# Stationary operands of the frame-mean and feed-forward matmuls widened from 117 to 128 columns, with zeroed padding

A Trainium2 kernel in raw Bass, reviewed for correctness before it was run.

## The reference

~~~python
import numpy as np
import jax
import jax.numpy as jnp
def _softmax(x, axis=-1):
    return jax.nn.softmax(x, axis=axis)
def _gelu(x):
    return jax.nn.gelu(x, approximate=True)
def _silu(x):
    return jax.nn.silu(x)
def _sigmoid(x):
    return jax.nn.sigmoid(x)
def _layernorm(x, axis=-1, eps=1e-05):
    m = jnp.mean(x, axis=axis, keepdims=True)
    v = jnp.var(x, axis=axis, keepdims=True)
    return (x - m) / jnp.sqrt(v + eps)
def _scatter_add(tgt, idx, src, axis=0):
    return tgt.at[idx].add(src)
def _segment_sum(src, seg, n):
    return jax.ops.segment_sum(src, seg, n)
kernel_name = 'mk_audio_tower_d1_tok_aud1d1024_r4_dce14c'
def setup_inputs(seed: int=0):
    np.random.seed(seed)
    _w = jnp.asarray
    def _rec_inputs():
        import jax
        import jax.numpy as jnp
        _rk = jax.random.key(seed)
        x = -0.000392918 + 0.999932 * jax.random.normal(jax.random.fold_in(_rk, 1), (16, 120000), jnp.float32)
        return x
    x = _rec_inputs()
    def _L0_tok_setup():
        import jax, jax.numpy as jnp
        import numpy as np
        FRAME_SIZE = 256
        HOP_LENGTH = 64
        HIDDEN_DIM = 256
        BATCH = 32
        SIGNAL_LEN = 131072
        key = jax.random.key(seed)
        k1, k2 = jax.random.split(key)
        audio = jax.random.normal(k1, (BATCH, SIGNAL_LEN), dtype=jnp.float32)
        W = jax.random.normal(k2, (FRAME_SIZE, HIDDEN_DIM), dtype=jnp.float32) * 0.02
        b = jnp.zeros((HIDDEN_DIM,), dtype=jnp.float32)
        return {'audio': audio, 'W': W, 'b': b}
    _L0_tok_all = _L0_tok_setup()
    _L0_tok_in = {k: v for k, v in _L0_tok_all.items() if k in ('W', 'b')}
    del _L0_tok_all
    def _L0_attn_setup():
        import jax, jax.numpy as jnp
        import numpy as np
        B, T, D, H = (8, 1024, 256, 8)
        def _block_linear(x, w, b):
            Bx, Tx, Dx = x.shape
            h, bw = (w.shape[0], w.shape[1])
            xb = x.reshape(Bx, Tx, h, bw)
            y = jnp.einsum('bthi,hij->bthj', xb, w) + b
            return y.reshape(Bx, Tx, Dx)
        def _rglru(x, a_param, ig_w, ig_b, ag_w, ag_b, sqrt_fn):
            gate_x = jax.nn.sigmoid(_block_linear(x, ig_w, ig_b))
            gate_a = jax.nn.sigmoid(_block_linear(x, ag_w, ag_b))
            log_a = -8.0 * gate_a * jax.nn.softplus(a_param)
            a = jnp.exp(log_a)
            a2 = jnp.exp(2.0 * log_a)
            multiplier = sqrt_fn(jnp.maximum(1.0 - a2, 1e-07))
            normed_x = x * gate_x * multiplier
            p = jnp.cumprod(a, axis=1)
            p_prefix = jnp.concatenate([jnp.ones_like(p[:, :1]), p[:, :-1]], axis=1)
            p_prefix = jnp.maximum(p_prefix, 1e-07)
            S = jnp.cumsum(normed_x / p_prefix, axis=1)
            h = p_prefix * S
            return (h, h[:, -1, :])
        def _reference_tuple_inner(x, segment_pos, a_param, ig_w, ig_b, ag_w, ag_b):
            y, last_h = _rglru(x, a_param, ig_w, ig_b, ag_w, ag_b, jnp.sqrt)
            return (y, last_h)
        key = jax.random.key(seed)
        k0, k1, k2, k3 = jax.random.split(key, 4)
        bw = D // H
        std = (1.0 / bw) ** 0.5
        x = jax.random.normal(k0, (B, T, D), dtype=jnp.float32)
        segment_pos = jnp.tile(jnp.arange(T, dtype=jnp.int32)[None, :], (B, 1))
        ig_w = jax.random.normal(k1, (H, bw, bw), dtype=jnp.float32) * std
        ig_b = jnp.zeros((H, bw), dtype=jnp.float32)
        ag_w = jax.random.normal(k2, (H, bw, bw), dtype=jnp.float32) * std
        ag_b = jnp.zeros((H, bw), dtype=jnp.float32)
        eps = 1e-08
        u = jax.random.uniform(k3, (D,), minval=0.9 ** 2 + eps, maxval=0.999 ** 2 + eps)
        a_param = jnp.log(jnp.exp(-0.5 * jnp.log(u)) - 1.0).astype(jnp.float32)
        return dict(x=x, segment_pos=segment_pos, a_param=a_param, ig_w=ig_w, ig_b=ig_b, ag_w=ag_w, ag_b=ag_b)
    _L0_attn_all = _L0_attn_setup()
    _L0_attn_in = {k: v for k, v in _L0_attn_all.items() if k in ('segment_pos', 'a_param', 'ig_w', 'ig_b', 'ag_w', 'ag_b')}
    del _L0_attn_all
    def _L0_ffn_setup():
        import jax, jax.numpy as jnp
        import numpy as np
        BLOCK = 32
        BETA = 4.0
        RANGE_SCALE = 0.5
        FP4_MAX = 6.0
        TINY = 1e-30
        def _fp4_round(a):
            e = jnp.clip(jnp.floor(jnp.log2(jnp.maximum(a, TINY))), 0.0, 2.0)
            step = jnp.exp2(e - 1.0)
            return jnp.round(a / step) * step
        def mxfp4_pseudo_quant(x, delta, block_size=BLOCK, beta=BETA, range_scale=RANGE_SCALE):
            shp = x.shape
            xb = x.reshape(-1, block_size)
            amax = jnp.max(jnp.abs(xb), axis=-1, keepdims=True)
            e = jnp.floor(jnp.log2(jnp.maximum(amax, TINY)))
            scale = jnp.where(amax > 0, jnp.exp2(e - 2.0), 1.0)
            d = range_scale * jnp.tanh(beta * delta)
            scale = scale * jnp.exp2(d)
            xs = xb / scale
            q = jnp.sign(xs) * _fp4_round(jnp.clip(jnp.abs(xs), 0.0, FP4_MAX))
            y = scale * (xs + jax.lax.stop_gradient(q - xs))
            return y.reshape(shp)
        key = jax.random.key(seed)
        ks = jax.random.split(key, 5)
        B, S, D_IN, D_OUT = (4, 2048, 256, 256)
        x = jax.random.normal(ks[0], (B, S, D_IN), dtype=jnp.float32)
        weight = jax.random.normal(ks[1], (D_OUT, D_IN), dtype=jnp.float32) * 0.02
        bias = jax.random.normal(ks[2], (D_OUT,), dtype=jnp.float32) * 0.02
        delta_w = jax.random.normal(ks[3], (D_OUT, D_IN // BLOCK), dtype=jnp.float32) * 0.01
        delta_act = jax.random.normal(ks[4], (1,), dtype=jnp.float32) * 0.01
        return {'x': x, 'weight': weight, 'bias': bias, 'delta_w': delta_w, 'delta_act': delta_act}
    _L0_ffn_all = _L0_ffn_setup()
    _L0_ffn_in = {k: v for k, v in _L0_ffn_all.items() if k in ('weight', 'bias', 'delta_w', 'delta_act')}
    del _L0_ffn_all
    return {'x': x, 'L0_tok_W': _L0_tok_in['W'], 'L0_tok_b': _L0_tok_in['b'], 'L0_attn_segment_pos': _L0_attn_in['segment_pos'], 'L0_attn_a_param': _L0_attn_in['a_param'], 'L0_attn_ig_w': _L0_attn_in['ig_w'], 'L0_attn_ig_b': _L0_attn_in['ig_b'], 'L0_attn_ag_w': _L0_attn_in['ag_w'], 'L0_attn_ag_b': _L0_attn_in['ag_b'], 'L0_ffn_weight': _L0_ffn_in['weight'], 'L0_ffn_bias': _L0_ffn_in['bias'], 'L0_ffn_delta_w': _L0_ffn_in['delta_w'], 'L0_ffn_delta_act': _L0_ffn_in['delta_act']}
def reference(x, L0_tok_W, L0_tok_b, L0_attn_segment_pos, L0_attn_a_param, L0_attn_ig_w, L0_attn_ig_b, L0_attn_ag_w, L0_attn_ag_b, L0_ffn_weight, L0_ffn_bias, L0_ffn_delta_w, L0_ffn_delta_act):
    import jax
    import jax.numpy as jnp
    def _L0_tok_ref(audio, W, b):
        import jax, jax.numpy as jnp
        import numpy as np
        FRAME_SIZE = 256
        HOP_LENGTH = 64
        HIDDEN_DIM = 256
        BATCH = 32
        SIGNAL_LEN = 131072
        signal_length = audio.shape[1]
        num_frames = (signal_length - FRAME_SIZE) // HOP_LENGTH + 1
        indices = jnp.arange(FRAME_SIZE)[None, :] + jnp.arange(num_frames)[:, None] * HOP_LENGTH
        frames = audio[:, indices]
        window = jnp.hanning(FRAME_SIZE).astype(audio.dtype)
        frames = frames * window[None, None, :]
        out = jnp.einsum('bnf,fh->bnh', frames, W) + b
        return out
    def _L0_attn_ref(x, segment_pos, a_param, ig_w, ig_b, ag_w, ag_b):
        import jax, jax.numpy as jnp
        import numpy as np
        B, T, D, H = (8, 1024, 256, 8)
        def _block_linear(x, w, b):
            Bx, Tx, Dx = x.shape
            h, bw = (w.shape[0], w.shape[1])
            xb = x.reshape(Bx, Tx, h, bw)
            y = jnp.einsum('bthi,hij->bthj', xb, w) + b
            return y.reshape(Bx, Tx, Dx)
        def _rglru(x, a_param, ig_w, ig_b, ag_w, ag_b, sqrt_fn):
            gate_x = jax.nn.sigmoid(_block_linear(x, ig_w, ig_b))
            gate_a = jax.nn.sigmoid(_block_linear(x, ag_w, ag_b))
            log_a = -8.0 * gate_a * jax.nn.softplus(a_param)
            a = jnp.exp(log_a)
            a2 = jnp.exp(2.0 * log_a)
            multiplier = sqrt_fn(jnp.maximum(1.0 - a2, 1e-07))
            normed_x = x * gate_x * multiplier
            p = jnp.cumprod(a, axis=1)
            p_prefix = jnp.concatenate([jnp.ones_like(p[:, :1]), p[:, :-1]], axis=1)
            p_prefix = jnp.maximum(p_prefix, 1e-07)
            S = jnp.cumsum(normed_x / p_prefix, axis=1)
            h = p_prefix * S
            return (h, h[:, -1, :])
        def _reference_tuple_inner(x, segment_pos, a_param, ig_w, ig_b, ag_w, ag_b):
            y, last_h = _rglru(x, a_param, ig_w, ig_b, ag_w, ag_b, jnp.sqrt)
            return (y, last_h)
        return _reference_tuple_inner(x, segment_pos, a_param, ig_w, ig_b, ag_w, ag_b)[0]
    def _L0_ffn_ref(x, weight, bias, delta_w, delta_act):
        import jax, jax.numpy as jnp
        import numpy as np
        BLOCK = 32
        BETA = 4.0
        RANGE_SCALE = 0.5
        FP4_MAX = 6.0
        TINY = 1e-30
        def _fp4_round(a):
            e = jnp.clip(jnp.floor(jnp.log2(jnp.maximum(a, TINY))), 0.0, 2.0)
            step = jnp.exp2(e - 1.0)
            return jnp.round(a / step) * step
        def mxfp4_pseudo_quant(x, delta, block_size=BLOCK, beta=BETA, range_scale=RANGE_SCALE):
            shp = x.shape
            xb = x.reshape(-1, block_size)
            amax = jnp.max(jnp.abs(xb), axis=-1, keepdims=True)
            e = jnp.floor(jnp.log2(jnp.maximum(amax, TINY)))
            scale = jnp.where(amax > 0, jnp.exp2(e - 2.0), 1.0)
            d = range_scale * jnp.tanh(beta * delta)
            scale = scale * jnp.exp2(d)
            xs = xb / scale
            q = jnp.sign(xs) * _fp4_round(jnp.clip(jnp.abs(xs), 0.0, FP4_MAX))
            y = scale * (xs + jax.lax.stop_gradient(q - xs))
            return y.reshape(shp)
        x_q = mxfp4_pseudo_quant(x, delta_act)
        w_q = mxfp4_pseudo_quant(weight, delta_w.reshape(-1, 1))
        return jnp.einsum('bsd,od->bso', x_q, w_q) + bias
    h = _L0_tok_ref(x, L0_tok_W, L0_tok_b)
    h = h + _L0_attn_ref(_layernorm(h, axis=-1), L0_attn_segment_pos, L0_attn_a_param, L0_attn_ig_w, L0_attn_ig_b, L0_attn_ag_w, L0_attn_ag_b)
    h = h + _L0_ffn_ref(_layernorm(h, axis=-1), L0_ffn_weight, L0_ffn_bias, L0_ffn_delta_w, L0_ffn_delta_act)
    return h
_drawn_inputs = setup_inputs
def setup_inputs(seed=0):
    import zlib
    import numpy as np
    out = dict(_drawn_inputs(seed))
    spreads = {'L0_tok_b': (0.0, 0.1), 'L0_attn_ig_b': (0.0, 0.1), 'L0_attn_ag_b': (0.0, 0.409)}
    factors = {'L0_ffn_weight': 21.737, 'L0_ffn_bias': 200.0, 'L0_ffn_delta_w': 200.0}
    for name, (base, spread) in spreads.items():
        noise = np.random.default_rng([zlib.crc32(name.encode()), seed]).standard_normal(out[name].shape)
        drawn = base * np.exp(spread * noise) if base else spread * noise
        out[name] = jnp.asarray(drawn.astype(out[name].dtype))
    for name, factor in factors.items():
        out[name] = (out[name] * factor).astype(out[name].dtype)
    return out
~~~

## The kernel before

This version passed the check below.

Parts that the change does not touch are left out, as marked.

~~~python
from contextlib import ExitStack
import concourse.bass as bass
from concourse import mybir
F32 = mybir.dt.float32
F32R = mybir.dt.float32r
BF16 = mybir.dt.bfloat16
I32 = mybir.dt.int32
ALU = mybir.AluOpType
ACT = mybir.ActivationFunctionType
AXIS = mybir.AxisListType
P = 128
FRAME, HOP, D = 256, 64, 256
HALVES = D // P
BATCH, SAMPLES = 16, 120000
FRAMES = (SAMPLES - FRAME) // HOP + 1
TILE = 117
TILES = 4
UNIT = TILE * TILES
UNITS = FRAMES // UNIT
ROWS = UNIT // 4 + 1
SPAN = 2 * ROWS
BLOCKS, BW = 8, 32
QB = D // BW
EPS = 1e-5
LN_1E7 = 16.118095650958319
SQRT_1EM7 = 3.1622776601683795e-4
LN2 = 0.6931471805599453
EXP_MASK = 0x7F800000
HALF_BIT = 0x00400000
TWO_22 = float(2 ** 22)
AUDIO, STATS, SPREAD = 0, 1, 1
TURN, ROUND, FFN, STORE = 8, 9, 10, 14
GATES = ((0, 4, 6), (6, 7, 11), (11, 12, 16), (16, 16, 16))
def behind(q, lag):
    return -((q - lag) // 4), (q - lag) % 4
RING = []
for _q in range(4):
    _first, _middle, _end = GATES[_q]
    _rows, _unit = behind(_q, STATS)
    RING.append(("stats", _unit, _rows))
    RING += [("gate", _n, 1) for _n in range(_first, _middle)]
    RING.append(("audio", _q, 0))
    RING += [("gate", _n, 1) for _n in range(_middle, _end)]
    RING += [("proj0", _q, 0), ("proj1", _q, 0), ("rstd", _unit, _rows)]
BANKS = 3
PER_BANK = len(RING) // BANKS
class Row:
    def __init__(self, half, parity):
        self.half, self.parity = half, parity
        self.fixed = isinstance(half, int)
    def back(self, n):
        t = self.parity - n
        return Row(self.half + (t // 2), t % 2)
    @property
    def v(self):
        return self.half * 2 + self.parity
    def runs(self, first, last):
        return not self.fixed or first <= self.v <= last
def ring_index(what, n):
    return next(i for i, entry in enumerate(RING) if entry[:2] == (what, n))
def bank_of(what, n):
    return ring_index(what, n) % BANKS
def bank_use(row, what, n):
    idx = ring_index(what, n)
    step = row.back(-RING[idx][2])
    def here(i, upto):
        return sum(1 for k, (_, _, back) in enumerate(RING[:upto])
                   if k % BANKS == idx % BANKS and 0 <= i - back < BATCH)
    if step.fixed:
        return sum(here(i, len(RING)) for i in range(step.v)) + here(step.v, idx + 1)
    return (step.v - 1) * PER_BANK + (here(0, len(RING)) + here(1, idx + 1))
def program(nc, x, tok_w, tok_b, a_param, ig_w, ig_b, ag_w, ag_b, ffn_w, ffn_b, delta_w, delta_act,
            hann, ident_d, out):
    ctx = ExitStack()
    with ctx:
        def sb(name, shape, dt=F32):
            return ctx.enter_context(nc.sbuf_tensor(name, shape, dt))
        def sem(name):
            return ctx.enter_context(nc.semaphore(name))
        raw = sb("raw", [ROWS, 2, 8, 192])
        audio_hi = sb("audio_hi", [P, 2, 2, SPAN], F32R)
        audio_lo = sb("audio_lo", [P, 2, 2, SPAN], F32R)
        resid = sb("resid", [P, 2, HALVES, FRAMES])
        normed = sb("normed", [P, 2, HALVES, FRAMES])
        squares = sb("squares", [P, HALVES, UNIT])
        gx = sb("gx", [P, HALVES, FRAMES])
        ga = sb("ga", [P, HALVES, FRAMES])
        cum = sb("cum", [P, HALVES, FRAMES + 2])
        ratio = sb("ratio", [P, HALVES, FRAMES])
        y2 = sb("y2", [TILE, TILES, D])
        scaled = sb("scaled", [TILE, TILES, D])
        magic = sb("magic", [TILE, TILES, D], BF16)
        shifted = sb("shifted", [TILE, TILES, D])
        rounded = sb("rounded", [TILE, TILES, D], BF16)
        quant = sb("quant", [TILE, TILES, D], BF16)
        quant_t = sb("quant_t", [P, HALVES, TILES, TILE + 1], F32R)
        out_sb = sb("out_sb", [TILE, 2, TILES, D])
        bn6 = sb("bn6", [TILE, TILES, 6])
        mv = sb("mv", [TILE, TILES, 2])
        var_eps = sb("var_eps", [TILE, TILES])
        rstd2 = sb("rstd2", [TILE, TILES])
        neg_mean = sb("neg_mean", [TILE, TILES])
        shift2 = sb("shift2", [TILE, TILES])
        amax = sb("amax", [TILE, TILES * QB])
        amax_c = sb("amax_c", [TILE, TILES * QB])
        pow2 = sb("pow2", [TILE, TILES * QB])
        inv_pow2 = sb("inv_pow2", [TILE, TILES * QB])
        inv_scale = sb("inv_scale", [TILE, TILES * QB])
        scale = sb("scale", [TILE, TILES * QB])
        var1 = sb("var1", [TILE, TILES])
        rstd1 = sb("rstd1", [TILE, TILES])
        diag = sb("diag", [TILE, TILES, TILE])
        mean_parts = sb("mean_parts", [TILE, 2, UNITS * TILES])
        mean_out = sb("mean_out", [TILE, 2, UNITS * TILES])
        w_hi = sb("w_hi", [P, 2, D], F32R)
        w_lo = sb("w_lo", [P, 2, D], F32R)
        wm_hl = sb("wm_hl", [P, 2, 2], F32R)
        wm_h0 = sb("wm_h0", [P, 2, 2], F32R)
        gate_w = sb("gate_w", [P, 2, HALVES, P])
        f_hi = sb("f_hi", [P, 2, D], F32R)
        f_lo = sb("f_lo", [P, 2, D], F32R)
        ident = sb("ident", [P, P])
        ident_bf = sb("ident_bf", [P, P], BF16)
        ones = sb("ones", [P, P])
        inv_d_col = sb("inv_d_col", [P, 1])
        ones_bf = sb("ones_bf", [3, TILE], BF16)
        bias3 = sb("bias3", [3, D], BF16)
        tok_bc = sb("tok_bc", [P, HALVES])
        gate_b = sb("gate_b", [P, 2, HALVES])
        neg8sp = sb("neg8sp", [P, HALVES])
        neg16sp = sb("neg16sp", [P, HALVES])
        cap = sb("cap", [P, HALVES])
        mean_b = sb("mean_b", [P, 1])
        inv_2d4 = sb("inv_2d4", [P, 1])
        act_2d = sb("act_2d", [P, 1])
        one_col = sb("one_col", [P, 1])
        eps_col = sb("eps_col", [P, 1])
        carrier = sb("carrier", [P, 1])
        minus_col = sb("minus_col", [P, 1])
        quarter_col = sb("quarter_col", [P, 1])
        minus_half = sb("minus_half", [P, TILES])
        tmp_small = sb("tmp_small", [P, 64])
        w_stage = gx[:, 0, 0:2 * D].rearrange("p (k d) -> p k d", k=2)
        fw = gx[:, 0, 2 * D:4 * D].rearrange("p (k d) -> p k d", k=2)
        fq = gx[:, 0, 4 * D:6 * D].rearrange("p (k d) -> p k d", k=2)
        fd = ga[:, 0, 0:16].rearrange("p (k b) -> p k b", k=2)
        fd2 = ga[:, 0, 16:32].rearrange("p (k b) -> p k b", k=2)
        fd3 = ga[:, 0, 32:48].rearrange("p (k b) -> p k b", k=2)
        fscale = ga[:, 0, 48:64]
        inv_d = ga[:, 0, 64:64 + P]
        fmagic = ga[:, 0, 256:256 + 2 * D].rearrange("p (k d) -> p k d", k=2)
        b_rows = ga[0:3, 1, 0:D]
        b_parts = magic[0:3, 0:3, :]
        def small(a, b):
            return tmp_small[:, a:b]
        work = [ctx.enter_context(nc.psum_tensor(f"work{n}", [P, 512], F32)) for n in range(BANKS)]
        hbank = ctx.enter_context(nc.psum_tensor("hbank", [P, 4, 512], F32))
        qbank = ctx.enter_context(nc.psum_tensor("qbank", [P, HALVES, TILES, P], BF16))
        consts_in = sem("consts_in")
# ... lines 160 to 163 left out
        pe_setup = sem("pe_setup")
        full = [sem(f"bank{n}_filled") for n in range(BANKS)]
        taken = [sem(f"bank{n}_taken") for n in range(BANKS)]
        raw_in = [sem("raw_in_even"), sem("raw_in_odd")]
        audio_hi_done = sem("audio_hi_done")
# ... lines 169 to 196 left out
        N_CONSTS = 11
        LAST = BATCH + 2
        LOOP_FROM, LOOP_TO = 4, BATCH
        def steps(eng, body, last=LAST):
            for i in range(LOOP_FROM):
                body(Row(i // 2, i % 2))
            with eng.Fori(LOOP_FROM // 2, LOOP_TO // 2, 1) as half:
                body(Row(half, 0))
                body(Row(half, 1))
            for i in range(LOOP_TO, last + 1):
                body(Row(i // 2, i % 2))
        def unit(step, q, lag):
# ... lines 209 to 219 left out
        def wait_taken(eng, row, what, n):
            wait(eng, taken[bank_of(what, n)], bank_use(row, what, n))
        def wait_full(eng, row, what, n):
            wait(eng, full[bank_of(what, n)], bank_use(row, what, n))
        @block.sync
        def _(sp):
            with nc.allow_non_contiguous_dma(reason="a few small vectors, once"):
# ... lines 227 to 238 left out
                for g, w in enumerate((ig_w, ag_w)):
                    for blk in range(BLOCKS):
                        at, k = BW * (blk % 4), blk // 4
                        sp.dma_start(gate_w[at:at + BW, g, k, at:at + BW], w[blk, :, :]).then_inc(gates_in, 16)
            def load(row):
                src = bass.AP(x.tensor, row.v * SAMPLES, [[P, ROWS], [P * (ROWS - 1), 8], [1, 192]])
# ... lines 245 to 262 left out
        def _(pe):
            mm = nc.tensor.matmul
            pe.wait_ge(consts_in, 16 * N_CONSTS)
            pe.wait_ge(dve_setup, 1)
            for k in range(HALVES):
                last = mm(work[0][:, 0:1], inv_d[:, :], small(2 + k, 3 + k), start=(k == 0), stop=(k == 1))
            last.then_inc(pe_setup, 1)
            pe.wait_ge(dve_setup, 2)
            for ki in range(2):
                for ko in range(2):
                    last = nc.tensor.transpose(hbank[:, ki, ko * P:(ko + 1) * P],
                                               fq[:, ko, ki * P:(ki + 1) * P], ident[:, :])
            last.then_inc(pe_setup, 1)
            pe.wait_ge(dve_setup, 3)
            pe.wait_ge(gates_in, 16 * 2 * BLOCKS)
            def fill(row, what, n):
                bank = bank_of(what, n)
                wait(pe, taken[bank], bank_use(row, what, n) - 1)
                return work[bank], full[bank]
            def turn_h2(row, q):
                wait(pe, h2_done, row.v * UNITS + q + 1)
                wait(pe, out_done, row.v * UNITS + q - 1)
                for t in range(TILES):
                    for k in range(HALVES):
                        last = mm(hbank[0:TILE, 2 * (q % 2) + t // 2, (t % 2) * D + k * P:(t % 2) * D + (k + 1) * P],
                                  resid[:, row.parity, k, q * UNIT + t * TILE:q * UNIT + (t + 1) * TILE],
                                  ident[:, :], is_transpose=True, start=(t % 2 == 0 and k == 0), stop=False,
                                  skip_group_check=True)
                last.then_inc(h2_turned, 1)
            def turn_quant(row, u):
                wait(pe, quant_done, row.v * UNITS + u + 1)
                wait(pe, quant_t_done, row.v * UNITS + u)
                for k in range(HALVES):
                    for t in range(TILES):
                        last = nc.tensor.transpose(qbank[:, k, t, 0:TILE], quant[:, t, k * P:(k + 1) * P],
                                                   ident_bf[0:TILE, 0:TILE])
                last.then_inc(quant_turned, 1)
            def feed_forward(row, u):
                wait(pe, quant_t_done, row.v * UNITS + u + 1)
                for t in range(TILES):
                    o = hbank[0:TILE, 2 * (u % 2) + t // 2, (t % 2) * D:(t % 2 + 1) * D]
                    mm(o, ones_bf[:, :], bias3[:, :], start=False, stop=False, skip_group_check=True)
                    for k in range(HALVES):
                        for w in (f_hi, f_lo):
                            last = mm(o, quant_t[:, k, t, 0:TILE], w[:, k, :], start=False,
                                      stop=(k == 1 and w is f_lo), skip_group_check=True)
                last.then_inc(ffn_done, 1)
            def audio(row, q):
                o, signal = fill(row, "audio", q)
                if q == 0:
                    wait(pe, raw_in[row.parity], 16 * (row.half + 1))
                for g in range(2):
                    for odd in range(2):
                        last = nc.tensor.transpose(o[:, g * SPAN + odd:(g + 1) * SPAN:2],
                                                   raw[:, row.parity, 2 * q + g, 64 * odd:64 * odd + P],
                                                   ident[0:ROWS, 0:ROWS])
                last.then_inc(signal, 1)
            def project(row, q):
                wait_taken(pe, row, "audio", q)
                for m in range(HALVES):
                    o, signal = fill(row, f"proj{m}", q)
                    parts = [(w, a) for w, a in ((w_hi, audio_hi), (w_hi, audio_lo), (w_lo, audio_hi))]
                    for n, (w, a) in enumerate(parts):
                        for k in range(2):
                            last = mm(o[:, 0:UNIT], w[:, k, m * P:(m + 1) * P],
                                      a[:, q % 2, :, 2 * k:2 * k + UNIT // 2],
                                      start=(n == 0 and k == 0), stop=(n == 2 and k == 1))
                    last.then_inc(signal, 1)
            def gates(row, first, end):
                for n in range(first, end):
                    k, u, g = n // 8, (n % 8) // 2, n % 2
                    if k == 0 and g == 0 and bank_of("rstd", u) != bank_of("gate", n):
                        wait_taken(pe, row, "rstd", u)
                    o, signal = fill(row, "gate", n)
                    mm(o[:, 0:UNIT], gate_w[:, g, k, :], normed[:, row.parity, k, u * UNIT:(u + 1) * UNIT],
                       start=True, stop=True).then_inc(signal, 1)
            def stats(row, q):
                wait_taken(pe, row, "proj1", q)
                o, signal = fill(row, "stats", q)
                for t in range(TILES):
                    for k in range(HALVES):
                        mm(o[0:TILE, t:t + 1], squares[:, k, t * TILE:(t + 1) * TILE], inv_d_col[:, :],
                           start=(k == 0), stop=(k == 1))
                for t in range(TILES):
                    for k in range(2):
                        for n, (a, w) in enumerate(((audio_hi, wm_hl), (audio_lo, wm_h0))):
                            at = (t % 2) * TILE + 2 * k
                            last = mm(o[0:TILE, P + 2 * t:P + 2 * t + 2],
                                      a[:, q % 2, t // 2, at:at + TILE], w[:, k, :],
                                      start=(k == 0 and n == 0), stop=(k == 1 and n == 1))
                last.then_inc(signal, 1)
            def spread_rstd(row, u):
                wait(pe, diag_done, row.v * UNITS + u + 1)
                o, signal = fill(row, "rstd", u)
                for t in range(TILES):
                    last = mm(o[:, t * TILE:(t + 1) * TILE], ones[0:TILE, :], diag[:, t, :],
                              start=True, stop=True)
                last.then_inc(signal, 1)
            def body(step):
                for q in range(UNITS):
                    now, before = unit(step, q, AUDIO), unit(step, q, STATS)
                    turn, done = unit(step, q, TURN), unit(step, q, FFN)
                    first, middle, end = GATES[q]
                    if done:
                        turn_quant(*done)
                    if before:
                        stats(*before)
                    if stage2(step):
                        gates(step.back(1), first, middle)
                    if now:
                        audio(*now)
                    if done:
                        feed_forward(*done)
                    if stage2(step):
                        gates(step.back(1), middle, end)
                    if turn:
                        turn_h2(*turn)
                    if now:
                        project(*now)
                    if before:
                        spread_rstd(*before)
            steps(pe, body)
        @block.scalar
        def _(act):
            f = nc.scalar.activation
            act.wait_ge(consts_in, 16 * N_CONSTS)
            f(small(8, 10), small(4, 6), ACT.Abs).then_inc(act_setup, 1)
            f(small(12, 13), small(6, 7), ACT.Tanh, scale=4.0).then_inc(act_setup, 1)
            f(fd2[:, :, :], fd[:, :, :], ACT.Tanh, scale=4.0).then_inc(act_setup, 1)
            act.wait_ge(act_setup, 3)
            f(small(10, 12), small(8, 10), ACT.Exp, scale=-1.0).then_inc(act_setup, 1)
            f(act_2d[:, :], small(12, 13), ACT.Exp, scale=0.5 * LN2).then_inc(act_setup, 1)
            f(small(13, 14), small(12, 13), ACT.Exp, scale=-0.5 * LN2).then_inc(act_setup, 1)
            f(fd3[:, :, :], fd2[:, :, :], ACT.Exp, scale=0.5 * LN2).then_inc(act_setup, 1)
            act.wait_ge(dve_setup, 1)
            f(small(16, 18), small(14, 16), ACT.Ln).then_inc(act_setup, 1)
            act.wait_ge(dve_setup, 3)
            def audio_split(row, q):
                wait_full(act, row, "audio", q)
                o = work[bank_of("audio", q)]
                f(audio_hi[:, q % 2, :, :], o[:, 0:2 * SPAN].rearrange("p (g s) -> p g s", g=2),
                  ACT.Copy).then_inc(audio_hi_done, 1)
            def centred(row, q):
                wait(act, h2_turned, (row.v - 2) * UNITS + q + 1)
                for k in range(HALVES):
                    wait_full(act, row, f"proj{k}", q)
                    bank = bank_of(f"proj{k}", q)
                    f(resid[:, row.parity, k, q * UNIT:(q + 1) * UNIT], work[bank][:, 0:UNIT], ACT.Identity,
                      bias=tok_bc[:, k:k + 1])
                    f(squares[:, k, :], work[bank][:, 0:UNIT], ACT.Square,
                      bias=tok_bc[:, k:k + 1]).then_inc(taken[bank], 1)
            def sigmoids(row, first, end):
                for n in range(first, end):
                    k, u, g = n // 8, (n % 8) // 2, n % 2
                    if n in (first, 8):
                        wait(act, rec_done, (row.v - 1) * HALVES + k + 1)
                    wait_full(act, row, "gate", n)
                    bank = bank_of("gate", n)
                    f((gx, ga)[g][:, k, u * UNIT:(u + 1) * UNIT], work[bank][:, 0:UNIT], ACT.Sigmoid,
                      bias=gate_b[:, g, k:k + 1]).then_inc(taken[bank], 1)
            def decay_squared(row, k):
                wait(act, cum_done, row.v * HALVES + k + 1)
                f(ga[:, k, :], ga[:, k, :], ACT.Exp, scale=neg16sp[:, k:k + 1]).then_inc(a2_done, 1)
            def decay_ratio(row, k):
                wait(act, diff_done, row.v * HALVES + k + 1)
                f(ratio[:, k, :], ratio[:, k, :], ACT.Exp, scale=neg8sp[:, k:k + 1]).then_inc(ratio_done, 1)
            def multiplier(row, k):
                wait(act, a2_done, row.v * HALVES + k + 1)
                f(ga[:, k, :], ga[:, k, :], ACT.Sqrt, bias=one_col[:, 0:1], scale=-1.0).then_inc(mult_done, 1)
            def normalise2(row, q):
                n = row.v * UNITS + q
                wait(act, shift2_done, n + 1)
                wait(act, scaled_done, n)
                for t in range(TILES):
                    last = f(y2[:, t, :], hbank[0:TILE, 2 * (q % 2) + t // 2, (t % 2) * D:(t % 2 + 1) * D],
                             ACT.Identity, bias=shift2[:, t:t + 1], scale=rstd2[:, t:t + 1])
                last.then_inc(y2_done, 1)
            def copy_quant(row, u):
                n = row.v * UNITS + u
                wait(act, quant_turned, n + 1)
                wait(act, ffn_done, n)
                f(quant_t[:, :, :, 0:TILE], qbank[:, :, :, 0:TILE], ACT.Copy).then_inc(quant_t_done, 1)
            def output(row, u):
                n = row.v * UNITS + u
# ... lines 447 to 449 left out
                for t in range(TILES):
                    at = u * TILES + t
                    last = f(out_sb[:, u % 2, t, :],
                             hbank[0:TILE, 2 * (u % 2) + t // 2, (t % 2) * D:(t % 2 + 1) * D],
                             ACT.Identity, bias=mean_out[:, row.parity, at:at + 1])
                last.then_inc(out_done, 1)
            def body(step):
                for q in range(UNITS):
# ... lines 458 to 469 left out
                        decay_ratio(row, 1)
                    if done:
                        output(*done)
                    if stage2(step):
                        sigmoids(row, middle, end)
                        if q == 2:
                            decay_squared(row, 0)
                        elif q == 3:
                            multiplier(row, 0)
                    if now:
                        centred(*now)
                    if turn:
                        normalise2(*turn)
                    if stage2(step) and q == 2:
                        decay_squared(row, 1)
            steps(act, body)
        @block.vector
        def _(dve):
            v = nc.vector
            count = [0]
            def link(instruction):
                count[0] += 1
                instruction.then_inc(dve_chain, 1)
                dve.wait_ge(dve_chain, count[0])
            v.memset(gate_w[:, :, :, :], 0.0).then_inc(gates_cleared, 1)
            v.memset(cum[:, :, 0:2], 0.0)
            v.memset(one_col[:, :], 1.0)
            v.memset(ones[:, :], 1.0)
            v.memset(inv_d_col[:, :], 1.0 / D)
            v.memset(eps_col[:, :], EPS)
            v.memset(minus_col[:, :], -1.0)
            v.memset(quarter_col[:, :], 0.25)
            v.memset(minus_half[:, :], -0.5)
            v.memset(ones_bf[:, :], 1.0)
            v.memset(wm_h0.bitcast(F32)[:, :, :], 0.0)
            link(v.memset(inv_d[:, :], 1.0 / D))
            dve.wait_ge(consts_in, 16 * N_CONSTS)
            v.tensor_copy(ident_bf[:, :], ident[:, :])
            dve.wait_ge(act_setup, 7)
            v.tensor_scalar(small(14, 16), small(10, 12), 1.0, None, ALU.add).then_inc(dve_setup, 1)
            for k in range(2):
                link(v.tensor_scalar(w_stage[:, k, :], w_stage[:, k, :], small(k, k + 1), None, ALU.mult))
                link(v.tensor_reduce(small(18 + k, 19 + k), w_stage[:, k, :], AXIS.X, ALU.add))
                link(v.tensor_scalar(small(20 + k, 21 + k), small(18 + k, 19 + k), 1.0 / D, None, ALU.mult))
                link(v.tensor_scalar(w_stage[:, k, :], w_stage[:, k, :], small(20 + k, 21 + k), None, ALU.subtract))
                link(v.tensor_copy(w_hi[:, k, :], w_stage[:, k, :]))
                link(v.tensor_tensor(w_lo[:, k, :], w_stage[:, k, :], w_hi[:, k, :].bitcast(F32), ALU.subtract))
                link(v.tensor_copy(wm_hl[:, k, 0:1], small(20 + k, 21 + k)))
                link(v.tensor_copy(wm_h0[:, k, 0:1], small(20 + k, 21 + k)))
                link(v.tensor_tensor(wm_hl[:, k, 1:2], small(20 + k, 21 + k), wm_hl[:, k, 0:1].bitcast(F32),
                                     ALU.subtract))
            dve.wait_ge(act_setup, 8)
            link(v.tensor_scalar(small(22, 24), small(14, 16), -1.0, 1e-30, ALU.add, ALU.max))
            link(v.reciprocal(small(24, 26), small(22, 24)))
            link(v.tensor_tensor(small(26, 28), small(24, 26), small(10, 12), ALU.mult))
            link(v.tensor_tensor(small(26, 28), small(26, 28), small(16, 18), ALU.mult))
            link(v.tensor_scalar(small(28, 30), small(10, 12), -0.5, 1.0, ALU.mult, ALU.add))
            link(v.tensor_tensor(small(28, 30), small(28, 30), small(10, 12), ALU.mult))
            link(v.tensor_tensor(small(26, 28), small(26, 28), small(28, 30), ALU.max))
            link(v.scalar_tensor_tensor(small(30, 32), small(4, 6), 0.0, small(26, 28), ALU.max, ALU.add))
            link(v.tensor_scalar(neg8sp[:, :], small(30, 32), -8.0, None, ALU.mult))
            link(v.tensor_scalar(neg16sp[:, :], small(30, 32), -16.0, None, ALU.mult))
            link(v.tensor_scalar(small(32, 34), small(30, 32), 8.0, 1e-30, ALU.mult, ALU.max))
            link(v.reciprocal(small(34, 36), small(32, 34)))
            link(v.tensor_scalar(cap[:, :], small(34, 36), LN_1E7, None, ALU.mult))
            link(v.tensor_scalar(inv_2d4[:, :], small(13, 14), 4.0, None, ALU.mult))
            dve.wait_ge(pe_setup, 1)
            link(v.tensor_copy(mean_b[:, :], work[0][:, 0:1]))
            link(v.tensor_scalar(tok_bc[:, :], small(2, 4), mean_b[:, 0:1], None, ALU.subtract))
            fblocks = fw.rearrange("p k (b c) -> p (k b) c", c=BW)
            link(v.tensor_reduce(small(36, 52), fblocks, AXIS.X, ALU.max, apply_absolute_value=True))
# ... lines 541 to 548 left out
            qblocks = fq.rearrange("p k (b c) -> p (k b) c", c=BW)
            link(v.tensor_tensor(fblocks, fblocks, per_block(small(36, 52), 2 * QB), ALU.mult))
            link(v.tensor_scalar(fmagic.bitcast(I32), fw.bitcast(I32), EXP_MASK, HALF_BIT, ALU.bitwise_and,
                                 ALU.bitwise_or))
            link(v.tensor_scalar(fmagic, fmagic, 1.5, TWO_22, ALU.max, ALU.mult))
            link(v.tensor_tensor(fq[:, :, :], fw[:, :, :], fmagic[:, :, :], ALU.add))
            link(v.tensor_tensor(fq[:, :, :], fq[:, :, :], fmagic[:, :, :], ALU.subtract))
            link(v.tensor_scalar(fq[:, :, :], fq[:, :, :], 6.0, -6.0, ALU.min, ALU.max))
            link(v.tensor_scalar(fscale[:, :], fscale[:, :], act_2d[:, 0:1], None, ALU.mult))
            v.tensor_tensor(qblocks, qblocks, per_block(fscale[:, :], 2 * QB), ALU.mult).then_inc(dve_setup, 1)
            link(v.tensor_copy(b_parts[:, 0, :], b_rows[:, :]))
            link(v.tensor_tensor(b_rows[:, :], b_rows[:, :], b_parts[:, 0, :], ALU.subtract))
            link(v.tensor_copy(b_parts[:, 1, :], b_rows[:, :]))
            link(v.tensor_tensor(b_rows[:, :], b_rows[:, :], b_parts[:, 1, :], ALU.subtract))
            link(v.tensor_copy(b_parts[:, 2, :], b_rows[:, :]))
            link(v.tensor_scalar(bias3[:, :], b_parts[:, 0, :], ident[0:3, 0:1], None, ALU.mult))
            for n in (1, 2):
                link(v.scalar_tensor_tensor(bias3[:, :], b_parts[:, n, :], ident[0:3, n:n + 1], bias3[:, :],
                                            ALU.mult, ALU.add))
            dve.wait_ge(pe_setup, 2)
            link(v.tensor_copy(f_hi[:, :, :], hbank[:, 0:2, 0:D]))
            v.tensor_tensor(f_lo[:, :, :], hbank[:, 0:2, 0:D], f_hi[:, :, :].bitcast(F32),
                            ALU.subtract).then_inc(dve_setup, 1)
            setup_links = count[0]
            CHAIN = 8
            def chained(row, q, n):
                dve.wait_ge(dve_chain, setup_links + CHAIN * UNITS * row.v + CHAIN * q + n)
            def chain(instruction, row, q, n):
                instruction.then_inc(dve_chain, 1)
                chained(row, q, n)
            def audio_split(row, q):
                wait(dve, audio_hi_done, row.v * UNITS + q + 1)
                bank = bank_of("audio", q)
                v.tensor_tensor(audio_lo[:, q % 2, :, :],
                                work[bank][:, 0:2 * SPAN].rearrange("p (g s) -> p g s", g=2),
                                audio_hi[:, q % 2, :, :].bitcast(F32), ALU.subtract).then_inc(taken[bank], 1)
            def take_stats(row, q):
                wait_full(dve, row, "stats", q)
                wait(dve, diag_done, row.v * UNITS + q)
                wait(dve, mean_moved, row.v - 1)
                bank = bank_of("stats", q)
                v.tensor_reduce(mean_parts[:, row.parity, q * TILES:(q + 1) * TILES],
                                work[bank][0:TILE, P:P + 2 * TILES].rearrange("p (t c) -> p t c", c=2),
                                AXIS.X, ALU.add)
                v.tensor_scalar(var1[:, :], work[bank][0:TILE, 0:TILES], EPS, None,
                                ALU.add).then_inc(taken[bank], 1)
            def normalise1(row, u):
                wait_full(dve, row, "rstd", u)
                bank = bank_of("rstd", u)
                v.tensor_tensor(normed[:, row.parity, :, u * UNIT:(u + 1) * UNIT],
                                resid[:, row.parity, :, u * UNIT:(u + 1) * UNIT],
                                work[bank][:, 0:UNIT].unsqueeze(1).broadcast_to([P, HALVES, UNIT]),
                                ALU.mult).then_inc(taken[bank], 1)
            def running_sum(row, k):
                wait_taken(dve, row, "gate", 8 * k + 7)
                wait(dve, h2_done, row.v * UNITS)
                v.tensor_tensor_scan(cum[:, k, 2:], ga[:, k, :], cap[:, k:k + 1].broadcast_to([P, FRAMES]),
                                     0.0, ALU.add, ALU.min).then_inc(cum_done, 1)
            def gated(row, k):
                wait_taken(dve, row, "gate", 8 * k + 6)
                v.tensor_tensor(gx[:, k, :], gx[:, k, :], normed[:, row.parity, k, :],
                                ALU.mult).then_inc(gated_done, 1)
            def recurrence(row, k):
                wait(dve, gated_done, row.v * HALVES + k + 1)
                wait(dve, mult_done, row.v * HALVES + k + 1)
                v.scalar_tensor_tensor(gx[:, k, :], ga[:, k, :], SQRT_1EM7, gx[:, k, :], ALU.max,
                                       ALU.mult).then_inc(rec_in_done, 1)
                wait(dve, rec_in_done, row.v * HALVES + k + 1)
                wait(dve, ratio_done, row.v * HALVES + k + 1)
                v.tensor_tensor_scan(cum[:, k, 2:], ratio[:, k, :], gx[:, k, :], 0.0, ALU.mult,
                                     ALU.add).then_inc(rec_done, 1)
            def stats2(row, q):
                wait(dve, h2_turned, row.v * UNITS + q + 1)
                for t in range(TILES):
                    last = v.bn_stats(bn6[:, t, :],
                                      hbank[0:TILE, 2 * (q % 2) + t // 2, (t % 2) * D:(t % 2 + 1) * D])
                last.then_inc(dve_chain, 1)
            def stats2_joined(row, q):
                wait(dve, shift2_done, row.v * UNITS + q)
                chained(row, q, 1)
                v.tensor_scalar(carrier[:, :], one_col[:, :], 1.0, None, ALU.mult)
                for t in range(TILES):
                    last = v.bn_aggr(mv[:, t, :], bn6[:, t, :])
                last.then_inc(stats2_done, 1)
            def block_exponents(row, q):
                n = row.v * UNITS + q
# ... lines 635 to 643 left out
            def round_fp4(row, q):
# ... lines 645 to 651 left out
                chain(v.tensor_tensor(shifted[:, :, :], scaled[:, :, :], magic[:, :, :], ALU.add), row, q, 7)
                chain(v.tensor_tensor(rounded[:, :, :], shifted[:, :, :], magic[:, :, :], ALU.subtract),
                      row, q, 8)
                v.tensor_scalar(rounded[:, :, :], rounded[:, :, :], 6.0, -6.0, ALU.min,
# ... lines 656 to 690 left out
        def _(pool):
            g = nc.gpsimd
            pool.wait_ge(dve_setup, 3)
            CHAIN = 4
# ... lines 695 to 712 left out
            def difference(row, k):
                wait(pool, cum_done, row.v * HALVES + k + 1)
                g.tensor_tensor(ratio[:, k, :], cum[:, k, 1:FRAMES + 1], cum[:, k, 0:FRAMES],
                                ALU.subtract).then_inc(diff_done, 1)
            def add_residual(row, u):
                wait(pool, rec_done, row.v * HALVES + 2)
# ... lines 719 to 771 left out
def kernel(**inputs):
    import numpy as np
    import concourse.bacc as bacc
    from concourse.bass_utils import run_bass_kernel_spmd as run
    nc = bacc.Bacc("TRN2", target_bir_lowering=False, num_devices=1)
    names = ["x", "L0_tok_W", "L0_tok_b", "L0_attn_a_param", "L0_attn_ig_w", "L0_attn_ig_b",
             "L0_attn_ag_w", "L0_attn_ag_b", "L0_ffn_weight", "L0_ffn_bias", "L0_ffn_delta_w",
# ... lines 779 to 782 left out
    args = [nc.dram_tensor(n, a.shape, mybir.dt.from_np(a.dtype), kind="ExternalInput").ap()
            for n, a in arrays.items()]
    args.append(nc.dram_tensor("out_dram", (BATCH, FRAMES, D), F32, kind="ExternalOutput").ap())
# ... lines 786 to 789 left out
~~~

## The change

The frame tile is 117 wide, so the frame-mean matmuls and the feed-forward matmuls load only 117 stationary columns. The change gives `audio_hi`, `audio_lo`, `quant_t` and `ones_bf` enough room for a full 128-column weight load, the width at which the fast weight load applies to non-fp32 operands. The padding columns, and the accumulator `hbank`, are set to zero once during setup. Consumers still read only the first `TILE` output partitions, so the results stay the same.

~~~diff
--- before.py
+++ after.py
@@ -18,8 +18,9 @@
 UNIT = TILE * TILES
 UNITS = FRAMES // UNIT
 ROWS = UNIT // 4 + 1
 SPAN = 2 * ROWS
+SPAN_PAD = SPAN + P - TILE + 1
 BLOCKS, BW = 8, 32
 QB = D // BW
 EPS = 1e-5
 LN_1E7 = 16.118095650958319
@@ -77,10 +78,10 @@
             return ctx.enter_context(nc.sbuf_tensor(name, shape, dt))
         def sem(name):
             return ctx.enter_context(nc.semaphore(name))
         raw = sb("raw", [ROWS, 2, 8, 192])
-        audio_hi = sb("audio_hi", [P, 2, 2, SPAN], F32R)
-        audio_lo = sb("audio_lo", [P, 2, 2, SPAN], F32R)
+        audio_hi = sb("audio_hi", [P, 2, 2, SPAN_PAD], F32R)
+        audio_lo = sb("audio_lo", [P, 2, 2, SPAN_PAD], F32R)
         resid = sb("resid", [P, 2, HALVES, FRAMES])
         normed = sb("normed", [P, 2, HALVES, FRAMES])
         squares = sb("squares", [P, HALVES, UNIT])
         gx = sb("gx", [P, HALVES, FRAMES])
@@ -92,9 +93,9 @@
         magic = sb("magic", [TILE, TILES, D], BF16)
         shifted = sb("shifted", [TILE, TILES, D])
         rounded = sb("rounded", [TILE, TILES, D], BF16)
         quant = sb("quant", [TILE, TILES, D], BF16)
-        quant_t = sb("quant_t", [P, HALVES, TILES, TILE + 1], F32R)
+        quant_t = sb("quant_t", [P, HALVES, TILES, P], F32R)
         out_sb = sb("out_sb", [TILE, 2, TILES, D])
         bn6 = sb("bn6", [TILE, TILES, 6])
         mv = sb("mv", [TILE, TILES, 2])
         var_eps = sb("var_eps", [TILE, TILES])
@@ -122,9 +123,9 @@
         ident = sb("ident", [P, P])
         ident_bf = sb("ident_bf", [P, P], BF16)
         ones = sb("ones", [P, P])
         inv_d_col = sb("inv_d_col", [P, 1])
-        ones_bf = sb("ones_bf", [3, TILE], BF16)
+        ones_bf = sb("ones_bf", [3, P], BF16)
         bias3 = sb("bias3", [3, D], BF16)
         tok_bc = sb("tok_bc", [P, HALVES])
         gate_b = sb("gate_b", [P, 2, HALVES])
         neg8sp = sb("neg8sp", [P, HALVES])
@@ -299,13 +300,13 @@
                 last.then_inc(quant_turned, 1)
             def feed_forward(row, u):
                 wait(pe, quant_t_done, row.v * UNITS + u + 1)
                 for t in range(TILES):
-                    o = hbank[0:TILE, 2 * (u % 2) + t // 2, (t % 2) * D:(t % 2 + 1) * D]
+                    o = hbank[:, 2 * (u % 2) + t // 2, (t % 2) * D:(t % 2 + 1) * D]
                     mm(o, ones_bf[:, :], bias3[:, :], start=False, stop=False, skip_group_check=True)
                     for k in range(HALVES):
                         for w in (f_hi, f_lo):
-                            last = mm(o, quant_t[:, k, t, 0:TILE], w[:, k, :], start=False,
+                            last = mm(o, quant_t[:, k, t, :], w[:, k, :], start=False,
                                       stop=(k == 1 and w is f_lo), skip_group_check=True)
                 last.then_inc(ffn_done, 1)
             def audio(row, q):
                 o, signal = fill(row, "audio", q)
@@ -346,10 +347,10 @@
                 for t in range(TILES):
                     for k in range(2):
                         for n, (a, w) in enumerate(((audio_hi, wm_hl), (audio_lo, wm_h0))):
                             at = (t % 2) * TILE + 2 * k
-                            last = mm(o[0:TILE, P + 2 * t:P + 2 * t + 2],
-                                      a[:, q % 2, t // 2, at:at + TILE], w[:, k, :],
+                            last = mm(o[:, P + 2 * t:P + 2 * t + 2],
+                                      a[:, q % 2, t // 2, at:at + P], w[:, k, :],
                                       start=(k == 0 and n == 0), stop=(k == 1 and n == 1))
                 last.then_inc(signal, 1)
             def spread_rstd(row, u):
                 wait(pe, diag_done, row.v * UNITS + u + 1)
@@ -399,9 +400,9 @@
             act.wait_ge(dve_setup, 3)
             def audio_split(row, q):
                 wait_full(act, row, "audio", q)
                 o = work[bank_of("audio", q)]
-                f(audio_hi[:, q % 2, :, :], o[:, 0:2 * SPAN].rearrange("p (g s) -> p g s", g=2),
+                f(audio_hi[:, q % 2, :, 0:SPAN], o[:, 0:2 * SPAN].rearrange("p (g s) -> p g s", g=2),
                   ACT.Copy).then_inc(audio_hi_done, 1)
             def centred(row, q):
                 wait(act, h2_turned, (row.v - 2) * UNITS + q + 1)
                 for k in range(HALVES):
@@ -499,9 +500,14 @@
             v.memset(eps_col[:, :], EPS)
             v.memset(minus_col[:, :], -1.0)
             v.memset(quarter_col[:, :], 0.25)
             v.memset(minus_half[:, :], -0.5)
-            v.memset(ones_bf[:, :], 1.0)
+            v.memset(ones_bf[:, 0:TILE], 1.0)
+            v.memset(ones_bf[:, TILE:P], 0.0)
+            v.memset(audio_hi.bitcast(F32)[:, :, :, SPAN:SPAN_PAD], 0.0)
+            v.memset(audio_lo.bitcast(F32)[:, :, :, SPAN:SPAN_PAD], 0.0)
+            v.memset(quant_t.bitcast(F32)[:, :, :, TILE:P], 0.0)
+            v.memset(hbank[:, :, :], 0.0)
             v.memset(wm_h0.bitcast(F32)[:, :, :], 0.0)
             link(v.memset(inv_d[:, :], 1.0 / D))
             dve.wait_ge(consts_in, 16 * N_CONSTS)
             v.tensor_copy(ident_bf[:, :], ident[:, :])
@@ -578,11 +584,11 @@
                 chained(row, q, n)
             def audio_split(row, q):
                 wait(dve, audio_hi_done, row.v * UNITS + q + 1)
                 bank = bank_of("audio", q)
-                v.tensor_tensor(audio_lo[:, q % 2, :, :],
+                v.tensor_tensor(audio_lo[:, q % 2, :, 0:SPAN],
                                 work[bank][:, 0:2 * SPAN].rearrange("p (g s) -> p g s", g=2),
-                                audio_hi[:, q % 2, :, :].bitcast(F32), ALU.subtract).then_inc(taken[bank], 1)
+                                audio_hi[:, q % 2, :, 0:SPAN].bitcast(F32), ALU.subtract).then_inc(taken[bank], 1)
             def take_stats(row, q):
                 wait_full(dve, row, "stats", q)
                 wait(dve, diag_done, row.v * UNITS + q)
                 wait(dve, mean_moved, row.v - 1)
~~~

## The check

The check is the build for the chip, then a run in the instruction-level simulator with its race detector on. The run must end, and the outputs must be finite and agree with the reference within bounds. The ways it can end:

A. it passes
B. a data race: two accesses to the same memory (SBUF, PSUM or DRAM) that nothing orders, a PSUM bank conflict among them
C. a semaphore race: a wait that different increments can meet, or an increment or clear that is not ordered with a wait and can change what the wait sees
D. deadlock or hang: instructions wait on each other for ever, whether the build finds the cycle, the simulator stops, or the run times out
E. NaN or inf turns up in an output or on the way
F. wrong values: finite, but they differ from the reference by more than the check allows
G. a read of memory that was never written or still holds another tile's data, or an access out of bounds
H. the build refuses the kernel: no space, an operand or instruction that the hardware rules do not allow, or a check of the builder such as low-precision accumulation
I. the chip stops the program with an error

## The review, before the run

**Bounds.** `FRAMES` = 1872, `UNIT` = 468, `ROWS` = 118, `SPAN` = 236 and `SPAN_PAD` = 236 + 128 − 117 + 1 = 248. In `stats`, `at = (t % 2) * TILE + 2 * k` is at most 119, so `at:at + P` ends at 247 and stays inside the 248-wide row. For t even the read ends at 130, all real audio. `project` ends at 2 + 234 = 236 and never touches the padding. `quant_t` and `ones_bf` are exactly 128 wide.

**Uninitialised reads.** The data writers cover `0:SPAN` (ScalarE for `audio_hi`, VectorE for `audio_lo`) and `0:TILE` (`copy_quant`). The new memsets cover `SPAN:SPAN_PAD` for both parities and both groups, `TILE:P` for every `k` and `t`, and `ones_bf[:, TILE:P]`. Nothing later overwrites the padding, so one memset serves every trip.

**Order of the padding.** All the memsets sit in the VectorE preamble, before every `dve_setup` increment. PE passes `pe.wait_ge(dve_setup, 3)` before its loop, and ScalarE does the same. The unsignalled memset of `ones`, which PE reads later, already relied on this in the passing version. None of the new memsets goes through `link`, so `setup_links` and every `chained` threshold keep their values.

**Reuse of `audio_*[q % 2]`.** The wider reads stay in the same parity and group. ScalarE overwrites a parity only after `wait_full(... "audio", q)`. PE signals that after the `stats` of unit q−2, in program order. Nothing changes here.

**`hbank`, the place that deserves the least trust.** `feed_forward` now accumulates on partitions 117–127 with `start=False`, while `turn_h2` transposes only into `hbank[0:TILE, ...]`.
- If the written-bits of those rows are clear, the bias matmul overwrites with 0, because `ones_bf` is zero there, and the rest add 0.
- If they are set, which the Trainium skill's PSUM page gives for a whole 32-partition quadrant, the matmul adds 0 to existing data. That data is the 0 from `v.memset(hbank[:, :, :], 0.0)`. In banks 0 and 1, columns 0–255, it is finite weights left by the setup transposes of `fq`.
- Either way it is finite, and `stats2`, `normalise2` and `output` all read `hbank[0:TILE, ...]`.

**`hbank` memset against PE and DVE.** PE first writes `hbank` after `pe.wait_ge(dve_setup, 2)`, and VectorE raises that after the memset. `f_hi` and `f_lo` read the transposes only after `pe_setup` reaches 2. The memset therefore cannot erase them.

**Bank conflicts.** 117 partitions already reach the fourth quadrant, so widening to 128 adds no bank × quadrant. `turn_h2` waits for `out_done` at n−1, which covers the unit of the same parity (n−2). `feed_forward` waits for `quant_t_done`, downstream of the ScalarE and VectorE reads of that unit.

**`work` bank in `stats`.** Each mean group has its own `start` and `stop`. A later `start` clears bits only after the earlier groups have finished. `take_stats` reads `0:TILE`. Rows 117–127 receive unused means of zero or neighbouring audio.

**Builder rules.** Writing an F32R tensor through `bitcast(F32)` with a memset already occurs for `wm_h0`. An F32R stationary operand 128 wide already occurs for `w_hi`. A start at element 117 was already used. Each matmul output stays within one bank. The memset over four banks is fp32 on VectorE, a legal dtype for PSUM. It is the only new instruction form, and multi-bank reads of `hbank` already passed.

**Space.** The visible SBUF tensors sum to about 191,000 bytes per partition, against about 208 KiB usable. The growth is roughly 730 bytes. PSUM remains 3 + 4 + 1 = 8 banks.

**Semaphores.** No increment, wait or loop trip changed.

**Numerics.** Rows 0–116 get the same products in the same order.

Chances: A 0.92, B 0.02, C 0.005, D 0.005, E 0.01, F 0.01, G 0.01, H 0.015, I 0.005.

Forecast: A

## The result

The version passed the check.

## Which parts matter

Each of these was run through the same check:

- the change without its part at lines 307 to 307 (from `last = mm(o, quant_t[:, k, t, 0:TILE], w[:, k, :], start=False,`) of the kernel before: was refused by the build ("AssertionError: matmul output partition dimension mismatch: expected 117 (lhsT free dimension), but got 128 /   line 385, in _: steps(pe, body) /   line 203, in steps: body(Row(i // 2, i % 2))")
- the change without its part at lines 503 to 584 (from `v.memset(ones_bf[:, :], 1.0)`) of the kernel before: was refused by the build ("AssertionError: tensor_tensor free size mismatch: AP[0] has 496 elements per partition, AP[1] has 472 elements per partition /   line 690, in _: steps(dve, body) /   line 203, in steps: body(Row(i // 2, i % 2))")

## Why

The widened code keeps every useful result on output partitions 0–116. It gives partitions 117–127 defined values that no printed reader uses.

**Padding that the wider loads read.** In `stats` the largest start is `at = (t % 2) * TILE + 2 * k` = 117 + 2 = 119, so `a[:, q % 2, t // 2, at:at + P]` ends at 247. `SPAN_PAD` is 236 + 128 − 117 + 1 = 248, so the slice fits with one column to spare.

Columns 236 to 247 are written once, by `v.memset(audio_hi.bitcast(F32)[:, :, :, SPAN:SPAN_PAD], 0.0)` and its `audio_lo` twin. The per-trip writers now stop at `0:SPAN` and cannot disturb them. `quant_t` works the same way: `copy_quant` writes `0:TILE` and the memset covers `TILE:P`. Without the memsets, the matmuls would read bytes never written; that was not run on its own.

**Order of the padding.** The new memsets stand before every `dve_setup` increment in VectorE's program. PE reads the padding only after `pe.wait_ge(dve_setup, 3)`. None of the new memsets is passed to `link`, so `setup_links` and the `chained` thresholds do not move.

**`hbank` rows 117–127.** `turn_h2` transposes into `hbank[0:TILE, ...]`, and `feed_forward` then accumulates into `hbank[:, ...]` with `start=False`. Where a written-bit is clear, the bias matmul writes `ones_bf` times `bias3`, which is 0 in those rows. Where it is set, zeros are added to what is there. That is 0 from `v.memset(hbank[:, :, :], 0.0)`, or finite setup transposes of `fq` in banks 0 and 1, columns 0–255.

`stats2`, `normalise2` and `output` all read `hbank[0:TILE, ...]`, so the extra rows do not reach `out`. The memset cannot erase the setup transposes: PE issues them after `pe.wait_ge(dve_setup, 2)`, and that count is raised after the memset in code order.

**Bank sharing.** An output of 117 partitions already reached the quadrant of partitions 96–127. The wider output therefore needs no new ordering by bank and quadrant. The waits on `taken`, `out_done` and `quant_t_done` are unchanged.

**What the partial runs decide.**
- With `quant_t[:, k, t, 0:TILE]` kept and the output widened, the build refused: "expected 117 (lhsT free dimension), but got 128". Stationary width and output partitions have to change together.
- Without the part at lines 503 to 584, the build refused with 496 elements against 472. That is 2 × 248 against 2 × 236: the VectorE `audio_split` still took the full rows of the widened tensors while the PSUM view had 2 × `SPAN`.

The second run removed the new memsets and the VectorE `audio_split` slices together and stopped at the shape check. It says nothing about whether each memset is needed.

**Not settled.** No run removes only the `hbank` memset, so the need for it is not shown. The zero tail of `ones_bf` was not tested separately either. No timing was shown, so any gain from 128 columns is open.

## On a chip

The pass leaves open whether the chip loads these weights any faster: the Trainium skill's page "TensorE: Matmul & The Clock Gate" ties the fast weight load to 128 weights and a non-fp32 dtype, and nothing shown says how `F32R` counts there. The PSUM page's written-bits, shared across a 32-partition quadrant on trn2, may make rows 117–127 of `hbank` accumulate; by the code the added terms are zero, the starting data is finite and nothing printed reads those rows inside the loop (the setup copies into `f_hi` and `f_lo` read them earlier).

## The review in hindsight

The forecast of A was right. The deciding step was the two-way argument on `hbank`: "If the written-bits of those rows are clear, the bias matmul overwrites with 0" and, if set, the matmul adds 0 to finite data. It needed no guess about how the bits are tracked, and it ended on the readers' `0:TILE` slices.

The bounds were worked out with numbers (a read ending at 247 in a 248-wide row). The order of the memsets was tied to a precedent, the unsignalled memset of `ones`, in the version that had passed.

The review checked that the data writers were narrowed to `0:SPAN`. It treated this only as coverage of memory. It did not say that the narrowing is also a shape requirement of the builder, which is what the second partial run showed.

## What to carry to other kernels

When a matmul's stationary operand is widened, widen its output partitions with it: the build compares the two. When a tensor gets padding, narrow every elementwise writer that fills its full slice from an unpadded operand, since the builder compares element counts per partition (seen here for `tensor_tensor`). Then check three things about the padding: what initialises it, which semaphore places that before the first wide read, and that no consumer reads the extra output partitions. For a group accumulating with `start=False`, work out the extra rows for both a set and a clear written-bit.
